# A change to a kernel

A Trainium2 kernel in Tile for eight cores. Each change is traced through the code before it is run; then its result is given, and at the end why.

## The inputs

From the reference program:

~~~python
kernel_name = 'mk_flamingo_gated_d1_seqx_r2_3cc987'
~~~

The reference program's inputs, by name, type and shape, before any split over the cores:

~~~text
x: bfloat16 [8, 512, 1024]
ctx_2048: bfloat16 [8, 512, 1024]
g_xattn: bfloat16 [1]
g_ffn: bfloat16 [1]
L0_xattn_time_decay: bfloat16 [1024]
L0_xattn_time_first: bfloat16 [1024]
L0_ffn_w1: bfloat16 [4096, 1024]
L0_ffn_b1: bfloat16 [4096]
L0_ffn_w2: bfloat16 [1024, 4096]
L0_ffn_b2: bfloat16 [1024]
~~~

## The kernel

This version passes the check below.

~~~python
import math
from contextlib import ExitStack
from concourse import mybir
from concourse.libnrt import PhysicalAddress, get_dma_mask_from_physical, logical_to_physical_core_id
from concourse.masks import make_identity
F = mybir.dt.float32
FR = mybir.dt.float32r
B = mybir.dt.bfloat16
H = mybir.dt.float16
ACT = mybir.ActivationFunctionType
OP = mybir.AluOpType
AX = mybir.AxisListType.X
ENG = mybir.EngineType
EIGHT = ("core_a", "core_b", "hbm")
GROUPS = [list(range(8))]
MAGIC = 1536.0
QMAX = 127.0
C28 = 28.0 * math.log(2.0)
NEG = -1.0e30
def input_shard_spec():
    return {
        "x": (EIGHT, None, None),
        "ctx_2048": (EIGHT, None, None),
        "L0_ffn_w1": (EIGHT, None),
        "L0_ffn_w2": (EIGHT, None),
    }
def kernel(tc, ins, outs):
    nc = tc.nc
    with nc.allow_low_precision(reason="float32r, fp16 and bf16 intermediates"):
        with tc.manual_schedule(engines={ENG.PE, ENG.DVE, ENG.Activation}):
            _body(tc, nc, ins, outs[0])
def _body(tc, nc, ins, out):
    v, s, g, pe, sy = nc.vector, nc.scalar, nc.gpsimd, nc.tensor, nc.sync
    x_in, c_in = ins["x"][0], ins["ctx_2048"][0]
    w1_in, w2_in = ins["L0_ffn_w1"], ins["L0_ffn_w2"]
    with ExitStack() as st:
        P = st.enter_context(tc.sbuf_pool(name="persist", bufs=1))
        PB = st.enter_context(tc.sbuf_pool(name="pb", bufs=2))
        PS = st.enter_context(tc.psum_pool(name="ps", bufs=2))
        def bank(shape, dt, name, tag):
            return PS.tile(shape, dt, name=name, tag=tag)
        st1 = ExitStack()
        S1 = st1.enter_context(tc.sbuf_pool(name="s1", bufs=1, side="right"))
        R1 = st1.enter_context(tc.sbuf_pool(name="r1", bufs=2, side="right"))
        x = S1.tile([128, 4, 1024], B, name="x")
        ctx = S1.tile([128, 4, 1024], B, name="ctx")
        w1 = P.tile([128, 4, 1024], B, name="w1", tag="W1_3")
        w2 = P.tile([128, 4096], B, name="w2")
        pack = P.tile([48, 128], B, name="pack")
        gb = P.tile([128, 2], B, name="gb")
        b2b = P.tile([128, 1024], B, name="b2b")
        for a in (0, 2, 1, 3):
            sy.dma_start(out=x[:, a, :], in_=x_in[a * 128 : (a + 1) * 128, :])
        s.dma_start(out=gb[:, 0:1], in_=ins["g_xattn"][:].partition_broadcast(128))
        s.dma_start(out=gb[:, 1:2], in_=ins["g_ffn"][:].partition_broadcast(128))
        s.dma_start(out=pack[0:32, :], in_=ins["L0_ffn_b1"].rearrange("(a p) -> a p", p=128))
        s.dma_start(out=pack[32:40, :], in_=ins["L0_xattn_time_decay"].rearrange("(a p) -> a p", p=128))
        s.dma_start(out=pack[40:48, :], in_=ins["L0_xattn_time_first"].rearrange("(a p) -> a p", p=128))
        sy.dma_start(out=w1[:, 0, :], in_=w1_in[0:128, :])
        sy.dma_start(out=ctx[:], in_=c_in.rearrange("(a p) c -> p a c", p=128))
        sy.dma_start(out=w1[:, 1:4, :], in_=w1_in[128:512, :].rearrange("(a p) c -> p a c", p=128))
        sy.dma_start(out=w2[:], in_=w2_in[:, :])
        sy.dma_start(out=b2b[:], in_=ins["L0_ffn_b2"][:].partition_broadcast(128))
        idf = P.tile([128, 128], F, name="idf")
        make_identity(nc, idf[:])
        onf = P.tile([128, 128], F, name="onf")
        g.memset(onf[:], 1.0)
        cst = P.tile([128, 2], F, name="cst")
        g.memset(cst[:, 0:1], MAGIC)
        g.memset(cst[:, 1:2], 1e-5)
        idb = P.tile([128, 128], B, name="idb")
        idh = P.tile([128, 128], H, name="idh")
        idr = P.tile([128, 128], FR, name="idr")
        nir = P.tile([128, 128], FR, name="nir")
        onr = P.tile([128, 128], FR, name="onr")
        mnr = P.tile([128, 128], FR, name="mnr")
        mnb = P.tile([128, 128], B, name="mnb")
        wrm = P.tile([128, 512], B, name="wrm")
        v.tensor_copy(idb[:], idf[:])
        v.tensor_copy(idr[:], idf[:])
        v.tensor_copy(idh[:], idf[:])
        v.tensor_scalar(nir[:], idf[:], -1.0, None, OP.mult)
        v.tensor_copy(onr[:], onf[:])
        v.tensor_scalar(mnr[:], onf[:], 1.0 / 1024, None, OP.mult)
        v.tensor_scalar(mnb[:], onf[:], 1.0 / 1024, None, OP.mult)
        v.memset(wrm[:], 0.0)
        dif = P.tile([128, 129], B, name="dif")
        g.memset(dif[:], 0.0)
        g.affine_select(out=dif[:], in_=dif[:], compare_op=OP.not_equal, fill=1.0, base=0,
                        pattern=[[-1, 129]], channel_multiplier=1)
        g.affine_select(out=dif[:], in_=dif[:], compare_op=OP.not_equal, fill=-1.0, base=1,
                        pattern=[[-1, 129]], channel_multiplier=1)
        S = S1.tile([128, 8, 513], F, name="S")
        g.memset(S[:, :, 0:1], NEG)
        gg = S1.tile([128, 4, 513], F, name="gg")
        g.memset(gg[:, :, 0:1], 0.0)
        def warm(n, tag, after=False):
            if after:
                v.memset(wrm[:, 0:2], 0.0)
            wp = bank([128, 512], F, "wp", tag)
            for i in range(n):
                pe.matmul(wp[:], idb[:], wrm[:], start=True, stop=True, skip_group_check=True)
        th = P.tile([128, 2], F, name="th")
        ngr = S1.tile([128, 128], FR, name="ngr")
        gih = S1.tile([128, 128], H, name="gih")
        s.preload_act_table_set("sigmoid_and_others")
        s.activation(th[:], gb[:], ACT.Tanh)
        s.preload_act_table_set("natural_log_exp_and_others")
        pk = bank([128, 48], B, "pk", "st")
        pe.transpose(pk[:], pack[:], idb[0:48, 0:48])
        prm = P.tile([128, 48], F, name="prm")
        v.tensor_copy(prm[:], pk[:])
        b1c, uc = prm[:, 0:32], prm[:, 40:48]
        wc = P.tile([128, 8], F, name="wc")
        s.activation(wc[:], prm[:, 32:40], ACT.Exp)
        ew = P.tile([128, 8], F, name="ew")
        s.activation(ew[:], wc[:], ACT.Exp, scale=-1.0)
        stats = S1.tile([128, 4, 2, 6], F, name="stats")
        mv = S1.tile([128, 4, 2], F, name="mv")
        rs = S1.tile([128, 4], F, name="rs")
        nm = S1.tile([128, 4], F, name="nm")
        xn = S1.tile([128, 4, 1024], FR, name="xn")
        def rstd1(a):
            s.activation(rs[:, a : a + 1], mv[:, a, 1:2], ACT.Ln, bias=cst[:, 1:2])
            s.activation(rs[:, a : a + 1], rs[:, a : a + 1], ACT.Exp, scale=-0.5)
        def bn(a):
            for j in range(2):
                v.bn_stats(stats[:, a, j, :], x[:, a, j * 512 : (j + 1) * 512])
            v.bn_aggr(mv[:, a, :], stats[:, a].rearrange("p j c -> p (j c)"))
        def xn_pool(a):
            v.scalar_tensor_tensor(nm[:, a : a + 1], mv[:, a, 0:1], -1.0, rs[:, a : a + 1], OP.mult, OP.mult)
            g.tensor_scalar(xn[:, a], x[:, a], rs[:, a : a + 1], nm[:, a : a + 1], OP.mult, OP.add)
        s.activation(xn[:, 2], x[:, 2], ACT.Identity, accum_out=stats[:, 2, 0, 0:1])
        s.activation(xn[:, 2], x[:, 2], ACT.Square, accum_out=stats[:, 2, 0, 1:2])
        bn(0)
        rstd1(0)
        bn(1)
        xn_pool(0)
        rstd1(1)
        v.tensor_scalar(mv[:, 2, 0:1], stats[:, 2, 0, 0:1], 1.0 / 1024, None, OP.mult)
        v.bn_stats(stats[:, 3, 0, :], x[:, 3, 0:512])
        v.tensor_tensor(stats[:, 2, 0, 2:3], mv[:, 2, 0:1], mv[:, 2, 0:1], OP.mult)
        xn_pool(1)
        v.scalar_tensor_tensor(mv[:, 2, 1:2], stats[:, 2, 0, 1:2], 1.0 / 1024, stats[:, 2, 0, 2:3], OP.mult, OP.subtract)
        v.bn_stats(stats[:, 3, 1, :], x[:, 3, 512:1024])
        v.tensor_scalar(mv[:, 2, 1:2], mv[:, 2, 1:2], 0.0, None, OP.max)
        v.bn_aggr(mv[:, 3, :], stats[:, 3].rearrange("p j c -> p (j c)"))
        rstd1(2)
        rstd1(3)
        for a in (2, 3):
            v.tensor_scalar(xn[:, a], x[:, a], mv[:, a, 0:1], rs[:, a : a + 1], OP.subtract, OP.mult)
        sw = P.tile([128, 4, 2], F, name="sw")
        W1 = [P.tile([128, 8, 8, 128], B, name=f"W1_{a}") for a in range(3)] + [None]
        sw1a = P.tile([128, 4, 8, 1], F, name="sw1a")
        wq = {}
        def w1_scale(a):
            v.tensor_reduce(sw[:, a, 0:1], w1[:, a, :], AX, OP.max, apply_absolute_value=True)
            v.tensor_scalar(sw[:, a, 0:1], sw[:, a, 0:1], 1.0 / QMAX, 1e-8, OP.mult, OP.max)
            v.reciprocal(sw[:, a, 1:2], sw[:, a, 0:1])
            wq[a] = q = PB.tile([128, 1024], H, name="q")
            g.tensor_scalar(q[:], w1[:, a], sw[:, a, 1:2], MAGIC, OP.mult, OP.add)
        def q_clamp(a):
            v.tensor_scalar(wq[a][:], wq[a][:], MAGIC - QMAX, MAGIC + QMAX, OP.max, OP.min)
        def q_tr(a, tag):
            tp = bank([128, 8, 128], H, "tp", tag)
            for k in range(8):
                pe.transpose(tp[:, k], wq[a][:, k * 128 : (k + 1) * 128], idh[:])
            wq[a] = tp
        def gather(dst, src, dst2=None, src2=None):
            outs = [dst] + ([dst2] if dst2 is not None else [])
            with tc.collective(replica_groups=GROUPS, shared_outs=outs, sems=1) as cc:
                i = 0
                if dst2 is not None:
                    i += cc.remote_dma_broadcast_einops(dst2, src2, remote_sem=cc.sems[0], repeat="R p f -> S p R f")
                i += cc.remote_dma_broadcast_einops(dst, src, remote_sem=cc.sems[0], repeat="R p f -> S p R f")
                cc.wait_inc(cc.sems[0], i, acquire=outs)
        def q_evac(a):
            wt = PB.tile([128, 8, 128], B, name="wt")
            v.tensor_scalar(wt[:], wq.pop(a)[:], MAGIC, None, OP.subtract)
            return wt
        def w1_send(a):
            wt = q_evac(a)
            if a == 3:
                W1[3] = P.tile([128, 8, 8, 128], B, name="W1_3", tag="W1_3")
            gather(W1[a][:].rearrange("p r k f -> p r (k f)"), wt[:].rearrange("p k f -> p (k f)"),
                   sw1a[:, a], sw[:, a, 0:1])
        def emit_k(ps, c, more):
            for a in range(4):
                pe.matmul(ps[:, a * 128 : (a + 1) * 128], xn[:, a, c * 128 : (c + 1) * 128], idr[:],
                          start=(a == 0), stop=(a == 3 and not more), skip_group_check=True)
        nkm = S1.tile([128, 8], F, name="nkm")
        nbs = S1.tile([128, 8], F, name="nbs")
        bg = S1.tile([128, 8], F, name="bg")
        eks, kps = {}, {}
        def kmat(c):
            kps[c] = kp = bank([128, 512], F, "kp", "k")
            emit_k(kp, c, False)
        def kview(c):
            return xn[:, :, c * 128 : (c + 1) * 128]
        def km(c):
            kp = kps.pop(c)
            v.tensor_reduce(nkm[:, c : c + 1], kp[:], AX, OP.max, negate=True)
            ek = R1.tile([128, 512], F, name="ek", bufs=4)
            s.activation(ek[:], kp[:], ACT.Exp, bias=nkm[:, c : c + 1])
            s.copy(kview(c).bitcast(F), kp[:].rearrange("p (a f) -> p a f", a=4))
            eks[c] = ek
        def sscan(c):
            v.tensor_tensor_scan(S[:, c, 1:513], ew[:, c : c + 1].to_broadcast([128, 512]), eks.pop(c)[:], 0.0,
                                 OP.mult, OP.add)
        def ln(c):
            s.activation(S[:, c, 1:513], S[:, c, 1:513], ACT.Ln, scale=float(2.0**28))
        sss, dvs, xps, dps, pps, sqs, stat, es = {}, {}, {}, {}, {}, {}, {}, {}
        x1 = P.tile([128, 8, 512], FR, name="x1")
        def dpm(c):
            g.tensor_tensor(kview(c).bitcast(F), kview(c).bitcast(F),
                            S[:, c, 0:512].rearrange("p (a f) -> p a f", a=4), OP.subtract)
        def gates(c):
            dp = kview(c).bitcast(F)
            gc = gg[:, c % 4, 1:513].rearrange("p (a f) -> p a f", a=4)
            s.activation(gc, dp, ACT.Sigmoid, bias=bg[:, c : c + 1], scale=-1.0)
            sss[c] = R1.tile([128, 512], F, name="ss", bufs=4)
            s.activation(sss[c][:].rearrange("p (a f) -> p a f", a=4), dp, ACT.Sigmoid, bias=nbs[:, c : c + 1], scale=-1.0)
        def dvm(c):
            dvs[c] = dv = bank([128, 512], F, "dv", "dv")
            for a in range(4):
                n = 129 if a < 3 else 128
                pe.matmul(dv[:, a * 128 : a * 128 + n], ctx[:, a, c * 128 : (c + 1) * 128], dif[:, 0:n],
                          start=(a == 0), stop=(a == 3), skip_group_check=True)
        def xpm(c):
            xps[c] = xp = bank([128, 512], F, "xp", ("xp", "xp", "k", "k")[c % 4])
            n = 0
            for a in range(4):
                for lhs, rhs in ((x, idb), (ctx, gih)):
                    pe.matmul(xp[:, a * 128 : (a + 1) * 128], lhs[:, a, c * 128 : (c + 1) * 128], rhs[:],
                              start=(n == 0), stop=False, skip_group_check=True)
                    n += 1
        def escan(c):
            es[c] = e = R1.tile([128, 512], F, name="e", bufs=3)
            v.tensor_tensor_scan(e[:], gg[:, c % 4, 0:512], dvs.pop(c)[:], 0.0, OP.mult, OP.add)
        def ppm(c):
            pps[c] = pp = R1.tile([128, 512], FR, name="pp")
            eng = g if c in POOL_PP else v
            eng.tensor_tensor(pp[:], es.pop(c)[:], sss.pop(c)[:], OP.mult)
        def xfm(c):
            pe.matmul(xps[c][:], ngr[:], pps.pop(c)[:], start=False, stop=True, skip_group_check=True)
        def x1c(c):
            xp = xps.pop(c)
            sqs[c] = sq = R1.tile([128, 512], B, name="sq")
            if c >= 6:
                s.activation(sq[:], xp[:], ACT.Square)
            s.copy(x1[:, c], xp[:])
            if c < 6:
                g.tensor_tensor(sq[:], x1[:, c].bitcast(F), x1[:, c].bitcast(F), OP.mult)
        def stats2(c):
            if c == 0:
                stat[0] = bank([128, 512], F, "sm", "st")
                stat[1] = bank([128, 512], F, "sq_ps", "st")
            pe.matmul(stat[0][:], mnr[:], x1[:, c], start=(c == 0), stop=(c == 7), skip_group_check=True)
            pe.matmul(stat[1][:], mnb[:], sqs.pop(c)[:], start=(c == 0), stop=(c == 7), skip_group_check=True)
        POOL_PP = ()
        v.tensor_scalar(gih[:], idf[:], th[:, 0:1], None, OP.mult)
        v.tensor_scalar(ngr[:], idf[:], th[:, 0:1], -1.0, OP.mult, OP.mult)
        kmat(0)
        kmat(1)
        for c in range(8):
            km(c)
            if c + 2 < 8:
                kmat(c + 2)
            if c >= 1:
                sscan(c - 1)
                ln(c - 1)
                dpm(c - 1)
            if c == 2:
                xpm(0)
                dvm(0)
            if c == 3:
                xpm(1)
                dvm(1)
            if c == 6:
                warm(3, "st", True)
        warm(3, "st", True)
        sscan(7)
        ln(7)
        v.scalar_tensor_tensor(nbs[:], uc, C28, nkm[:], OP.add, OP.add)
        v.scalar_tensor_tensor(bg[:], wc[:], C28, nkm[:], OP.add, OP.add)
        v.tensor_scalar(nbs[:], nbs[:], -1.0, None, OP.mult)
        v.tensor_scalar(bg[:], bg[:], -1.0, None, OP.mult)
        warm(8, "st", True)
        s.preload_act_table_set("sigmoid_and_others")
        dpm(7)
        for i in range(11):
            if i < 8:
                gates(i)
            if 3 <= i:
                x1c(i - 3)
            if i < 8:
                escan(i)
            if 1 <= i < 7:
                dvm(i + 1)
                xpm(i + 1)
            if i >= 4:
                stats2(i - 4)
            if 1 <= i < 9:
                ppm(i - 1)
                xfm(i - 1)
            if i == 8:
                s.preload_act_table_set("natural_log_exp_and_others")
        ZT = ("xp", "xp", "dv", "dv", "k", "st", "k", "st")
        zs = {}
        def z_a(c):
            zs[c] = zp = bank([128, 512], F, "zp", ZT[c])
            pe.matmul(zp[:], idr[:], x1[:, c], start=True, stop=False, skip_group_check=True)
        w1_scale(0)
        z_a(0)
        z_a(1)
        stats2(7)
        w1_scale(1)
        z_a(2)
        z_a(3)
        rst = S1.tile([128, 512], F, name="rst")
        m2 = R1.tile([128, 512], F, name="m2", tag="e", bufs=3)
        nmr = S1.tile([1, 512], FR, name="nmr")
        s.activation(m2[:], stat[0][:], ACT.Square)
        s.mul(nmr[:], stat[0][0:1, :], -1.0)
        v.tensor_tensor(rst[:], stat[1][:], m2[:], OP.subtract)
        v.tensor_scalar(rst[:], rst[:], 0.0, 1e-5, OP.max, OP.add)
        q_clamp(0)
        q_tr(0, "k")
        w1_send(0)
        z_a(4)
        am = S1.tile([128, 8], F, name="am")
        xh = S1.tile([128, 8, 512], F, name="xh", tag="S")
        azs = {}
        def absz(c):
            if c >= 5:
                z_a(c)
            pe.matmul(zs[c][:], onr[0:1, :], nmr[:], start=False, stop=True, skip_group_check=True)
            azs[c] = az = R1.tile([128, 512], F, name="az", tag="ek", bufs=4)
            s.activation(az[:], zs[c][:], ACT.Abs)
        absz(0)
        absz(1)
        s.activation(rst[:], rst[:], ACT.Ln)
        s.activation(rst[:], rst[:], ACT.Exp, scale=-0.5)
        for c in range(8):
            if c >= 2:
                absz(c)
            az = azs.pop(c)
            v.tensor_tensor_reduce(az[:], az[:], rst[:], 1.0, 0.0, OP.mult, OP.max, am[:, c : c + 1])
        z0 = R1.tile([128, 512], F, name="z0", tag="e", bufs=3)
        s.copy(z0[:], zs[4][:])
        zc = {4: z0}
        for c in (7, 6, 5):
            zc[c] = R1.tile([128, 512], F, name="zc", tag="ss", bufs=4)
            s.copy(zc[c][:], zs[c][:])
            g.tensor_tensor(xh[:, c], zc[c][:], rst[:], OP.mult)
        def scale_send(cols, name, tag):
            loc = P.tile([128, 1], F, name=name + "l")
            v.tensor_reduce(loc[:], cols, AX, OP.max)
            bp = bank([128, 128], F, "bp", tag)
            pe.matmul(bp[:], loc[:].to_broadcast([128, 128]), idf[:], start=True, stop=True)
            v.tensor_reduce(loc[:], bp[:], AX, OP.max)
            al = P.tile([128, 8, 1], F, name=name + "a")
            gather(al[:], loc[:])
            return al
        def scale_recv(al, name):
            sc = P.tile([128, 2], F, name=name + "s")
            v.tensor_reduce(sc[:, 0:1], al[:].rearrange("p r f -> p (r f)"), AX, OP.max)
            v.tensor_scalar(sc[:, 0:1], sc[:, 0:1], 1.0 / QMAX, 1e-8, OP.mult, OP.max)
            v.reciprocal(sc[:, 1:2], sc[:, 0:1])
            return sc
        def xhm(c):
            v.tensor_tensor(xh[:, c], zc.get(c, zs[c])[:], rst[:], OP.mult)
        s.preload_act_table_set("gelu_and_others")
        al = scale_send(am[:], "gx", "k")
        for c in range(5):
            xhm(c)
        q_clamp(1)
        q_tr(1, "xp")
        warm(14, "k")
        sx = scale_recv(al, "gx")
        xq = P.tile([128, 8, 512], B, name="xq")
        ssc = P.tile([128, 4, 8], F, name="ssc")
        def xq_a(eng, c, n):
            t = R1.tile([128, 2, 512], H, name="xq16", tag="ss", bufs=4)[:, 0:n]
            if eng is s:
                s.activation(t, xh[:, c : c + n], ACT.Identity, bias=cst[:, 0:1], scale=sx[:, 1:2])
            else:
                eng.tensor_scalar(t, xh[:, c : c + n], sx[:, 1:2], MAGIC, OP.mult, OP.add)
            return t, c, n
        def xq_b(t, c, n):
            v.tensor_scalar(t, t, MAGIC - QMAX, MAGIC + QMAX, OP.max, OP.min)
        def xq_c(t, c, n):
            v.tensor_scalar(xq[:, c : c + n], t, MAGIC, None, OP.subtract)
        t0 = xq_a(v, 0, 1)
        t1 = xq_a(s, 1, 1)
        xq_b(*t0)
        t2 = xq_a(v, 2, 1)
        xq_c(*t0)
        t3 = xq_a(s, 3, 1)
        xq_b(*t2)
        xq_b(*t1)
        xq_c(*t2)
        xq_c(*t1)
        t6 = xq_a(s, 6, 2)
        xq_b(*t3)
        t4 = xq_a(v, 4, 2)
        xq_c(*t3)
        xq_b(*t4)
        xq_c(*t4)
        xq_b(*t6)
        xq_c(*t6)
        w1_send(1)
        st1.close()
        S2 = st.enter_context(tc.sbuf_pool(name="s2", bufs=1, side="right"))
        R2 = st.enter_context(tc.sbuf_pool(name="r2", bufs=2, side="right"))
        HT = [S2.tile([128, 8, 512], F, name="h0")]
        hm = P.tile([128, 32], F, name="hm")
        order = [(a, r) for a in range(4) for r in range(8)]
        TAGS = ("k", "dv", "xp", "st")
        def mm1(group):
            pss = [bank([128, 512], F, "mm", TAGS[idx % 4]) for idx in group]
            for k in range(8):
                for idx, ps in zip(group, pss):
                    a, r = order[idx]
                    pe.matmul(ps[:], W1[a][:, r, k, :], xq[:, k, :], start=(k == 0), stop=(k == 7))
            for idx, ps in zip(group, pss):
                a, r = order[idx]
                it = r * 4 + a
                if r == 0:
                    v.tensor_scalar(ssc[:, a], sw1a[:, a, :, 0], sx[:, 0:1], None, OP.mult)
                    if a:
                        HT.append(P.tile([128, 8, 512], F, name=f"h{a}", tag=f"W1_{a - 1}"))
                s.activation(HT[a][:, r], ps[:], ACT.Gelu, bias=b1c[:, it : it + 1], scale=ssc[:, a, r : r + 1])
                v.tensor_reduce(hm[:, idx : idx + 1], HT[a][:, r], AX, OP.max, apply_absolute_value=True)
        sw2 = P.tile([128, 6], F, name="sw2")
        frow = S2.tile([128, 8, 128], F, name="frow")
        W2 = S2.tile([128, 4, 8, 8, 128], B, name="W2")
        xb = [S2.tile([128, 1024], B, name=f"xb{a}") for a in range(2)]
        def w2_part(a):
            v.tensor_reduce(sw2[:, a : a + 1], w2[:, a * 1024 : (a + 1) * 1024], AX, OP.max, apply_absolute_value=True)
        def w2_scale():
            v.tensor_reduce(sw2[:, 4:5], sw2[:, 0:4], AX, OP.max)
            v.tensor_scalar(sw2[:, 4:5], sw2[:, 4:5], 1.0 / QMAX, 1e-8, OP.mult, OP.max)
            v.reciprocal(sw2[:, 5:6], sw2[:, 4:5])
        rows = {}
        def w2_dg():
            rows[0] = dg = P.tile([128, 128], F, name="dg", tag="dg")
            v.tensor_scalar(dg[:], idf[:], sw2[:, 4:5], None, OP.mult)
        def w2_row(tag):
            rows[1] = bp = bank([128, 128], F, "bp", tag)
            pe.matmul(bp[:], onf[:], rows[0][:], start=True, stop=True)
        def w2_row2():
            row = P.tile([128, 128], F, name="row", tag="dg")
            v.tensor_copy(row[:], rows[1][:])
            gather(frow[:], row[:])
        def w2_q(a):
            wq[4 + a] = q = PB.tile([128, 1024], H, name="q")
            g.tensor_scalar(q[:], w2[:, a * 1024 : (a + 1) * 1024], sw2[:, 5:6], MAGIC, OP.mult, OP.add)
        def w2_send(a):
            wt = q_evac(4 + a)
            gather(W2[:, a].rearrange("p r k f -> p r (k f)"), wt[:].rearrange("p k f -> p (k f)"))
        def b2s():
            v.tensor_scalar(b2b[:], b2b[:], th[:, 1:2], None, OP.mult)
        def xbt(a, j, tag):
            if len(xb) == a:
                xb.append(PB.tile([128, 1024], B, name=f"xb{a}", tag="q"))
            tp = bank([128, 4, 128], FR, "tpx", tag)
            for c in range(4):
                pe.transpose(tp[:, c], x1[:, j * 4 + c, a * 128 : (a + 1) * 128], idr[:])
            v.tensor_tensor(xb[a][:, j * 512 : (j + 1) * 512], tp[:].bitcast(F).rearrange("p c f -> p (c f)"),
                            b2b[:, j * 512 : (j + 1) * 512], OP.add)
        side = {
            3: lambda t: w1_scale(2),
            5: lambda t: (q_clamp(2), w1_scale(3)),
            7: lambda t: (q_tr(2, t), q_clamp(3)),
            8: lambda t: (w1_send(2), w2_part(0)),
            9: lambda t: (q_tr(3, t), w2_part(1)),
            10: lambda t: (w1_send(3), w2_part(2)),
            11: lambda t: (w2_part(3), w2_scale(), w2_q(0)),
            12: lambda t: (w2_q(1), w2_dg(), b2s()),
            13: lambda t: q_clamp(4),
            14: lambda t: (q_clamp(5), w2_row(t)),
            15: lambda t: (q_tr(4, t), w2_row2()),
            16: lambda t: (w2_send(0), w2_q(2)),
            17: lambda t: q_tr(5, t),
            18: lambda t: (w2_send(1), w2_q(3), q_clamp(6)),
            20: lambda t: (q_tr(6, t), q_clamp(7)),
            21: lambda t: w2_send(2),
            22: lambda t: q_tr(7, t),
            23: lambda t: w2_send(3),
        }
        for n in range(6):
            side[24 + n] = lambda t, n=n: xbt(n // 2, n % 2, t)
        mm1(range(0, 4))
        side[3](None)
        for idx in range(4, 32):
            mm1((idx,))
            if idx in side:
                side[idx](TAGS[(idx + 1) % 4])
        warm(8, "st")
        al2 = scale_send(hm[:], "gh", "k")
        for n in range(6, 8):
            xbt(n // 2, n % 2, TAGS[n // 2])
        warm(10, "st")
        sh = scale_recv(al2, "gh")
        hq = [HT[i // 8][:, i % 8].bitcast(B)[:, 0:512] for i in range(32)]
        h16 = {}
        def hq_a(i):
            h16[i] = t = R2.tile([128, 512], H, name="h16", bufs=4)
            if i % 4 == 0:
                v.tensor_scalar(t[:], HT[i // 8][:, i % 8], sh[:, 1:2], MAGIC, OP.mult, OP.add)
            else:
                s.activation(t[:], HT[i // 8][:, i % 8], ACT.Identity, bias=cst[:, 0:1], scale=sh[:, 1:2])
        def hq_b(i):
            v.tensor_scalar(h16[i][:], h16[i][:], MAGIC - QMAX, MAGIC + QMAX, OP.max, OP.min)
        def hq_c(i):
            v.tensor_scalar(hq[i], h16.pop(i)[:], MAGIC, None, OP.subtract)
        for i in range(33):
            if i < 32:
                hq_a(i)
                hq_b(i)
            if i == 0:
                hq_c(0)
            elif i > 1:
                hq_c(i - 1)
        frow2 = frow[:].rearrange("p r f -> p (r f)")
        v.tensor_scalar(frow2, frow2, th[:, 1:2], sh[:, 0:1], OP.mult, OP.mult)
        O = P.tile([128, 8, 512], B, name="O", tag="w2")
        pieces = [(a, j * 512, 512) for a in range(4) for j in range(2)]
        pieces[7:] = [(3, 512, 256), (3, 768, 256)]
        of = [n * 512 for n in range(8)] + [7 * 512 + 256]
        Of = O[:].rearrange("p n f -> p (n f)")
        def evac(n, ps):
            a, h0, w = pieces[n]
            tmp = PB.tile([128, 512], F, name="tmp", tag="wt")
            v.tensor_tensor(tmp[:, 0:w], ps[:], frow2[:, h0 : h0 + w], OP.mult)
            v.tensor_tensor(Of[:, of[n] : of[n] + w], tmp[:, 0:w], xb[a][:, h0 : h0 + w], OP.add)
        def product(ns):
            pss = [bank([128, pieces[n][2]], F, "mm", TAGS[n % 4]) for n in ns]
            for idx in range(32):
                ag, rg = order[idx]
                it = rg * 4 + ag
                for n, ps in zip(ns, pss):
                    a, h0, w = pieces[n]
                    pe.matmul(ps[:], hq[idx][:, a * 128 : (a + 1) * 128],
                              W2[:, it // 8, h0 // 128 : (h0 + w) // 128, it % 8, :],
                              start=(idx == 0), stop=(idx == 31))
            for n, ps in zip(ns, pss):
                evac(n, ps)
        def to_root(cc, sems, ns, evs, first):
            for arm in tc.SwitchCoreId([ENG.Pool, ENG.SP], n=256):
                me = arm.logical % 8
                top = logical_to_physical_core_id(arm.logical - me, arm.node_id_4, trn_type="TRN2")
                if me:
                    pa = PhysicalAddress.from_phys(top, node_id=arm.node_id_4)
                    mask = get_dma_mask_from_physical(int(arm) % 128, top)
                    for n, sem in zip(ns, sems):
                        cc.remote_dma(evs[n][:, me, :], Of[:, of[n] : of[n] + pieces[n][2]], remote_sem=sem,
                                      pid=pa.pnc, routing_id=pa.rid, dma_engine_mask=mask)
                else:
                    if first:
                        cc.wait_entry_barrier(synchronizes=[evs[ns[0]]])
                    senders = [logical_to_physical_core_id(arm.logical + r, arm.node_id_4, trn_type="TRN2")
                               for r in range(1, 8)]
                    total = sum(bin(get_dma_mask_from_physical(p, top)).count("1") for p in senders)
                    for n, sem in zip(ns, sems):
                        a, h0, w = pieces[n]
                        rows = slice(a * 128, (a + 1) * 128)
                        sy.dma_start(out=out[0, rows, h0 : h0 + w], in_=Of[:, of[n] : of[n] + w])
                        cc.wait_inc(sem, total, acquire=[evs[n]])
                        sy.dma_start(out=out[1:8, rows, h0 : h0 + w].rearrange("r p c -> p r c"), in_=evs[n][:, 1:8, :])
        def ev_pair(tag, ws):
            e = P.tile([128, 8192], B, name="ev", tag=tag)
            at, res = 0, []
            for w in ws:
                res.append(e[:, at : at + 8 * w].rearrange("p (r f) -> p r f", r=8))
                at += 8 * w
            return res
        product((0, 1, 2, 3))
        evs = dict(enumerate(ev_pair("W1_3", (512, 512)) + ev_pair("x1", (512, 512))))
        with tc.collective(replica_groups=GROUPS, shared_outs=[evs[n] for n in range(4)], sems=5) as cc:
            passed = cc.remote_sem_update_broadcast(cc.sems[4]).ins
            to_root(cc, cc.sems[:4], range(4), evs, False)
            cc.wait_inc(cc.sems[4], passed.remote_sem_inc(), acquire=[evs[0]])
        ev2 = ev_pair("W1_3", (512, 512)) + ev_pair("x1", (512, 256, 256))
        evs.update({4 + i: e for i, e in enumerate(ev2)})
        with tc.collective(replica_groups=GROUPS, shared_outs=ev2, sems=5) as cc:
            for n in range(4, 9):
                product((n,))
                to_root(cc, cc.sems[n - 4 : n - 3], (n,), evs, n == 4)
~~~

## The check

Each version is built for the chip and then run in the instruction-level simulator with its race detector on. The run must end, and the outputs must be finite and agree with the reference within bounds. A version can fail by a data race, a semaphore race, a deadlock, NaN or inf, wrong values, a read of memory that it has not written, or a refusal by the build. The simulator fills memory that was never written with NaN and refuses most reads of bytes that still belong to an earlier tile. Tile gives a tile its slot at its first write; tiles of one tag take their slots in the order in which the code first writes them, while other ready work may be reordered; a deadlock over slots is found when the kernel is built.

## Change 1, to the kernel above

~~~diff
--- before.py
+++ after.py
@@ -51,11 +51,11 @@
         b2b = P.tile([128, 1024], B, name="b2b")
         for a in (0, 2, 1, 3):
             sy.dma_start(out=x[:, a, :], in_=x_in[a * 128 : (a + 1) * 128, :])
-        s.dma_start(out=gb[:, 0:1], in_=ins["g_xattn"][:].partition_broadcast(128))
-        s.dma_start(out=gb[:, 1:2], in_=ins["g_ffn"][:].partition_broadcast(128))
-        s.dma_start(out=pack[0:32, :], in_=ins["L0_ffn_b1"].rearrange("(a p) -> a p", p=128))
-        s.dma_start(out=pack[32:40, :], in_=ins["L0_xattn_time_decay"].rearrange("(a p) -> a p", p=128))
-        s.dma_start(out=pack[40:48, :], in_=ins["L0_xattn_time_first"].rearrange("(a p) -> a p", p=128))
+        sy.dma_start(out=gb[:, 0:1], in_=ins["g_xattn"][:].partition_broadcast(128))
+        sy.dma_start(out=gb[:, 1:2], in_=ins["g_ffn"][:].partition_broadcast(128))
+        sy.dma_start(out=pack[0:32, :], in_=ins["L0_ffn_b1"].rearrange("(a p) -> a p", p=128))
+        sy.dma_start(out=pack[32:40, :], in_=ins["L0_xattn_time_decay"].rearrange("(a p) -> a p", p=128))
+        sy.dma_start(out=pack[40:48, :], in_=ins["L0_xattn_time_first"].rearrange("(a p) -> a p", p=128))
         sy.dma_start(out=w1[:, 0, :], in_=w1_in[0:128, :])
         sy.dma_start(out=ctx[:], in_=c_in.rearrange("(a p) c -> p a c", p=128))
         sy.dma_start(out=w1[:, 1:4, :], in_=w1_in[128:512, :].rearrange("(a p) c -> p a c", p=128))
@@ -65,9 +65,10 @@
         make_identity(nc, idf[:])
         onf = P.tile([128, 128], F, name="onf")
         g.memset(onf[:], 1.0)
-        cst = P.tile([128, 2], F, name="cst")
+        cst = P.tile([128, 4], F, name="cst")
         g.memset(cst[:, 0:1], MAGIC)
-        g.memset(cst[:, 1:2], 1e-5)
+        g.memset(cst[:, 1:2], -0.5)
+        g.memset(cst[:, 2:3], -MAGIC)
         idb = P.tile([128, 128], B, name="idb")
         idh = P.tile([128, 128], H, name="idh")
         idr = P.tile([128, 128], FR, name="idr")
@@ -104,51 +105,53 @@
         ngr = S1.tile([128, 128], FR, name="ngr")
         gih = S1.tile([128, 128], H, name="gih")
         s.preload_act_table_set("sigmoid_and_others")
-        s.activation(th[:], gb[:], ACT.Tanh)
-        s.preload_act_table_set("natural_log_exp_and_others")
         pk = bank([128, 48], B, "pk", "st")
         pe.transpose(pk[:], pack[:], idb[0:48, 0:48])
         prm = P.tile([128, 48], F, name="prm")
         v.tensor_copy(prm[:], pk[:])
         b1c, uc = prm[:, 0:32], prm[:, 40:48]
         wc = P.tile([128, 8], F, name="wc")
-        s.activation(wc[:], prm[:, 32:40], ACT.Exp)
         ew = P.tile([128, 8], F, name="ew")
-        s.activation(ew[:], wc[:], ACT.Exp, scale=-1.0)
         stats = S1.tile([128, 4, 2, 6], F, name="stats")
         mv = S1.tile([128, 4, 2], F, name="mv")
         rs = S1.tile([128, 4], F, name="rs")
         nm = S1.tile([128, 4], F, name="nm")
         xn = S1.tile([128, 4, 1024], FR, name="xn")
-        def rstd1(a):
-            s.activation(rs[:, a : a + 1], mv[:, a, 1:2], ACT.Ln, bias=cst[:, 1:2])
-            s.activation(rs[:, a : a + 1], rs[:, a : a + 1], ACT.Exp, scale=-0.5)
+        ve = S1.tile([128, 4], F, name="ve")
         def bn(a):
             for j in range(2):
                 v.bn_stats(stats[:, a, j, :], x[:, a, j * 512 : (j + 1) * 512])
             v.bn_aggr(mv[:, a, :], stats[:, a].rearrange("p j c -> p (j c)"))
-        def xn_pool(a):
-            v.scalar_tensor_tensor(nm[:, a : a + 1], mv[:, a, 0:1], -1.0, rs[:, a : a + 1], OP.mult, OP.mult)
-            g.tensor_scalar(xn[:, a], x[:, a], rs[:, a : a + 1], nm[:, a : a + 1], OP.mult, OP.add)
+            v.tensor_scalar(ve[:, a : a + 1], mv[:, a, 1:2], 0.0, 1e-5, OP.max, OP.add)
+        def rstd1(a):
+            g.tensor_tensor(rs[:, a : a + 1], ve[:, a : a + 1], cst[:, 1:2], OP.pow)
+        def nmean(a):
+            g.tensor_scalar(nm[:, a : a + 1], mv[:, a, 0:1], rs[:, a : a + 1], -1.0, OP.mult, OP.mult)
         s.activation(xn[:, 2], x[:, 2], ACT.Identity, accum_out=stats[:, 2, 0, 0:1])
         s.activation(xn[:, 2], x[:, 2], ACT.Square, accum_out=stats[:, 2, 0, 1:2])
         bn(0)
         rstd1(0)
+        nmean(0)
+        g.tensor_scalar(xn[:, 0], x[:, 0], rs[:, 0:1], nm[:, 0:1], OP.mult, OP.add)
         bn(1)
-        xn_pool(0)
         rstd1(1)
+        nmean(1)
         v.tensor_scalar(mv[:, 2, 0:1], stats[:, 2, 0, 0:1], 1.0 / 1024, None, OP.mult)
+        s.activation(th[:], gb[:], ACT.Tanh)
         v.bn_stats(stats[:, 3, 0, :], x[:, 3, 0:512])
         v.tensor_tensor(stats[:, 2, 0, 2:3], mv[:, 2, 0:1], mv[:, 2, 0:1], OP.mult)
-        xn_pool(1)
+        v.bn_stats(stats[:, 3, 1, :], x[:, 3, 512:1024])
         v.scalar_tensor_tensor(mv[:, 2, 1:2], stats[:, 2, 0, 1:2], 1.0 / 1024, stats[:, 2, 0, 2:3], OP.mult, OP.subtract)
-        v.bn_stats(stats[:, 3, 1, :], x[:, 3, 512:1024])
-        v.tensor_scalar(mv[:, 2, 1:2], mv[:, 2, 1:2], 0.0, None, OP.max)
         v.bn_aggr(mv[:, 3, :], stats[:, 3].rearrange("p j c -> p (j c)"))
+        v.tensor_scalar(ve[:, 2:4], mv[:, 2:4, 1], 0.0, 1e-5, OP.max, OP.add)
         rstd1(2)
         rstd1(3)
+        s.activation(xn[:, 1], x[:, 1], ACT.Identity, bias=nm[:, 1:2], scale=rs[:, 1:2])
         for a in (2, 3):
             v.tensor_scalar(xn[:, a], x[:, a], mv[:, a, 0:1], rs[:, a : a + 1], OP.subtract, OP.mult)
+        s.preload_act_table_set("natural_log_exp_and_others")
+        s.activation(wc[:], prm[:, 32:40], ACT.Exp)
+        s.activation(ew[:], wc[:], ACT.Exp, scale=-1.0)
         sw = P.tile([128, 4, 2], F, name="sw")
         W1 = [P.tile([128, 8, 8, 128], B, name=f"W1_{a}") for a in range(3)] + [None]
         sw1a = P.tile([128, 4, 8, 1], F, name="sw1a")
@@ -174,12 +177,15 @@
                     i += cc.remote_dma_broadcast_einops(dst2, src2, remote_sem=cc.sems[0], repeat="R p f -> S p R f")
                 i += cc.remote_dma_broadcast_einops(dst, src, remote_sem=cc.sems[0], repeat="R p f -> S p R f")
                 cc.wait_inc(cc.sems[0], i, acquire=outs)
-        def q_evac(a):
+        def q_evac(a, act=False):
             wt = PB.tile([128, 8, 128], B, name="wt")
-            v.tensor_scalar(wt[:], wq.pop(a)[:], MAGIC, None, OP.subtract)
+            if act:
+                s.activation(wt[:], wq.pop(a)[:], ACT.Identity, bias=cst[:, 2:3])
+            else:
+                v.tensor_scalar(wt[:], wq.pop(a)[:], MAGIC, None, OP.subtract)
             return wt
-        def w1_send(a):
-            wt = q_evac(a)
+        def w1_send(a, act=False):
+            wt = q_evac(a, act)
             if a == 3:
                 W1[3] = P.tile([128, 8, 8, 128], B, name="W1_3", tag="W1_3")
             gather(W1[a][:].rearrange("p r k f -> p r (k f)"), wt[:].rearrange("p k f -> p (k f)"),
@@ -246,8 +252,10 @@
         def x1c(c):
             xp = xps.pop(c)
             sqs[c] = sq = R1.tile([128, 512], B, name="sq")
-            if c >= 6:
+            if c == 6:
                 s.activation(sq[:], xp[:], ACT.Square)
+            if c == 7:
+                v.tensor_tensor(sq[:], xp[:], xp[:], OP.mult)
             s.copy(x1[:, c], xp[:])
             if c < 6:
                 g.tensor_tensor(sq[:], x1[:, c].bitcast(F), x1[:, c].bitcast(F), OP.mult)
@@ -288,7 +296,7 @@
         warm(8, "st", True)
         s.preload_act_table_set("sigmoid_and_others")
         dpm(7)
-        for i in range(11):
+        for i in range(9):
             if i < 8:
                 gates(i)
             if 3 <= i:
@@ -303,20 +311,25 @@
             if 1 <= i < 9:
                 ppm(i - 1)
                 xfm(i - 1)
-            if i == 8:
-                s.preload_act_table_set("natural_log_exp_and_others")
         ZT = ("xp", "xp", "dv", "dv", "k", "st", "k", "st")
         zs = {}
         def z_a(c):
             zs[c] = zp = bank([128, 512], F, "zp", ZT[c])
             pe.matmul(zp[:], idr[:], x1[:, c], start=True, stop=False, skip_group_check=True)
+        x1c(6)
+        x1c(7)
+        s.preload_act_table_set("natural_log_exp_and_others")
         w1_scale(0)
+        stats2(5)
         z_a(0)
         z_a(1)
+        stats2(6)
         stats2(7)
         w1_scale(1)
         z_a(2)
         z_a(3)
+        z_a(4)
+        q_clamp(0)
         rst = S1.tile([128, 512], F, name="rst")
         m2 = R1.tile([128, 512], F, name="m2", tag="e", bufs=3)
         nmr = S1.tile([1, 512], FR, name="nmr")
@@ -324,10 +337,6 @@
         s.mul(nmr[:], stat[0][0:1, :], -1.0)
         v.tensor_tensor(rst[:], stat[1][:], m2[:], OP.subtract)
         v.tensor_scalar(rst[:], rst[:], 0.0, 1e-5, OP.max, OP.add)
-        q_clamp(0)
-        q_tr(0, "k")
-        w1_send(0)
-        z_a(4)
         am = S1.tile([128, 8], F, name="am")
         xh = S1.tile([128, 8, 512], F, name="xh", tag="S")
         azs = {}
@@ -341,9 +350,12 @@
         absz(1)
         s.activation(rst[:], rst[:], ACT.Ln)
         s.activation(rst[:], rst[:], ACT.Exp, scale=-0.5)
+        q_tr(0, "k")
         for c in range(8):
             if c >= 2:
                 absz(c)
+            if c == 3:
+                w1_send(0, True)
             az = azs.pop(c)
             v.tensor_tensor_reduce(az[:], az[:], rst[:], 1.0, 0.0, OP.mult, OP.max, am[:, c : c + 1])
         z0 = R1.tile([128, 512], F, name="z0", tag="e", bufs=3)
@@ -372,7 +384,7 @@
             v.tensor_tensor(xh[:, c], zc.get(c, zs[c])[:], rst[:], OP.mult)
         s.preload_act_table_set("gelu_and_others")
         al = scale_send(am[:], "gx", "k")
-        for c in range(5):
+        for c in range(3):
             xhm(c)
         q_clamp(1)
         q_tr(1, "xp")
@@ -391,24 +403,32 @@
             v.tensor_scalar(t, t, MAGIC - QMAX, MAGIC + QMAX, OP.max, OP.min)
         def xq_c(t, c, n):
             v.tensor_scalar(xq[:, c : c + n], t, MAGIC, None, OP.subtract)
-        t0 = xq_a(v, 0, 1)
-        t1 = xq_a(s, 1, 1)
-        xq_b(*t0)
-        t2 = xq_a(v, 2, 1)
-        xq_c(*t0)
-        t3 = xq_a(s, 3, 1)
-        xq_b(*t2)
-        xq_b(*t1)
-        xq_c(*t2)
-        xq_c(*t1)
-        t6 = xq_a(s, 6, 2)
-        xq_b(*t3)
-        t4 = xq_a(v, 4, 2)
-        xq_c(*t3)
-        xq_b(*t4)
-        xq_c(*t4)
-        xq_b(*t6)
-        xq_c(*t6)
+        a7 = xq_a(v, 7, 1)
+        a6 = xq_a(s, 6, 1)
+        xq_b(*a7)
+        a0 = xq_a(v, 0, 1)
+        xq_c(*a7)
+        a5 = xq_a(s, 5, 1)
+        xq_b(*a0)
+        xq_b(*a6)
+        xq_c(*a0)
+        xq_c(*a6)
+        xhm(3)
+        a1 = xq_a(s, 1, 1)
+        xq_b(*a5)
+        xhm(4)
+        xq_c(*a5)
+        a3 = xq_a(s, 3, 1)
+        xq_b(*a1)
+        a2 = xq_a(v, 2, 1)
+        xq_c(*a1)
+        a4 = xq_a(s, 4, 1)
+        xq_b(*a2)
+        xq_b(*a3)
+        xq_c(*a2)
+        xq_c(*a3)
+        xq_b(*a4)
+        xq_c(*a4)
         w1_send(1)
         st1.close()
         S2 = st.enter_context(tc.sbuf_pool(name="s2", bufs=1, side="right"))
@@ -419,10 +439,10 @@
         TAGS = ("k", "dv", "xp", "st")
         def mm1(group):
             pss = [bank([128, 512], F, "mm", TAGS[idx % 4]) for idx in group]
-            for k in range(8):
+            for n, k in enumerate((7, 0, 6, 5, 1, 2, 3, 4)):
                 for idx, ps in zip(group, pss):
                     a, r = order[idx]
-                    pe.matmul(ps[:], W1[a][:, r, k, :], xq[:, k, :], start=(k == 0), stop=(k == 7))
+                    pe.matmul(ps[:], W1[a][:, r, k, :], xq[:, k, :], start=(n == 0), stop=(n == 7))
             for idx, ps in zip(group, pss):
                 a, r = order[idx]
                 it = r * 4 + a
~~~

### Trace

1. The diff, hunk by hunk.
 - The five `gb`/`pack` loads move from the ACT queue to SP.
 - `cst` grows to 4 columns: MAGIC, -0.5, -MAGIC, and one unwritten.
 - LayerNorm 1: `rstd1` becomes a Pool `pow`, `ve` [128,4] is new, `nmean` runs on Pool, `xn[:, 1]` moves to ACT, and the Tanh, `wc` and `ew` activations move later.
 - `q_evac`/`w1_send` gain an ACT form.
 - `x1c(7)` squares on DVE.
 - The loop shrinks to 9 trips, with its tail written out and reordered. `z_a(4)` and `q_clamp(0)` move earlier, `q_tr(0)` and `w1_send(0)` later.
 - `xhm(3)` and `xhm(4)` move into a reordered quantization sequence of eight single-chunk `xq16` tiles.
 - `mm1` takes k in the order 7,0,6,5,1,2,3,4.

2. Loads. The SP copies write the same bytes of `gb` and `pack`: rows 0:32, 32:40 and 40:48. The transpose of `pack` and the Tanh of `gb` still depend on them through Tile. No other line relied on the ACT queue.

3. `cst`. Does anything still read column 1 as 1e-5? Its only reader was the Ln in `rstd1`, which is removed. `rst` adds the immediate 1e-5. Column 0 keeps MAGIC, column 2 feeds the new evacuation, and column 3 has no reader.

4. LayerNorm 1. `bn(0)` and `bn(1)` write `ve[:, 0]` and `ve[:, 1]` before `rstd1` reads them. `ve[:, 2:4]` is written from `mv[:, 2:4, 1]`, shape [128,2], after the scalar_tensor_tensor that fills `mv[:, 2, 1]` and the `bn_aggr` that fills `mv[:, 3]`. The base is at least 1e-5, so `pow` with -0.5 stays finite. All operands are in SBUF, which Pool can reach. The Trainium skill does not say whether Pool supports `pow` in a two-tensor instruction; that remains a small unknown.

5. ACT order there: Identity and Square of row 2, Tanh, Identity of row 1, then the Exp pair. Row 1 waits on Pool's `rs` and `nm`, which wait on DVE's `bn(1)`. DVE reaches `bn(1)` after `prm`, which waits on PE, DMA and, through `idb`, Pool's earlier `make_identity`, none of them behind `bn(1)`, so no cycle forms. `th`, `wc` and `ew` are all written before their readers `gih`, `bg` and `sscan(0)`. Row 1 computes `x*rs + nm` with nm = -mean*rs, as the Pool form did.

6. Loop trips. At i=3, `x1c(0)` runs; at i=8, `x1c(5)`, `stats2(4)`, `ppm(7)` and `xfm(7)`. The tail then gives `x1c(6)`, `x1c(7)`, `stats2(5)`, two `z_a`, `stats2(6)` and `stats2(7)`. Every chunk is covered once, and the stop at c=7 remains last.

7. Tag `sq`, two slots. `sq7` is now coded ahead of `stats2(5)`, which frees `sq5`. Can DVE stall for ever? `stats2(5)` on PE follows `xfm(7)`, whose `pp` DVE wrote earlier, and needs `x1[5]` from ACT and `sq5` from Pool. None of these waits on the later DVE work. PE proceeds, and `sq7` gets its slot.

8. Operands of the new square: `v.tensor_tensor(sq[:], xp[:], xp[:], OP.mult)`. Here `xp = xps.pop(7)`, a tile from `bank(...)` with tag "k", hence PSUM. Both tensor inputs therefore come from PSUM. The Trainium skill's "PSUM — Partial Sum Buffer" page allows a VectorE instruction at most one tensor input from PSUM; a second is read as zeros, silently, on the chip. Neither exception on that page fits: this is no pointer scalar and no MATCH_VALUE_LOAD pair. The former line was an ACT Square with one PSUM input, and chunks 0 to 5 square from `x1` in SBUF. The operand breaks a hardware rule.

9. If it is not refused, what follows? With zeros, `sq7` is all 0, and `stat[1]` lacks one eighth of the second-moment channels. `rst` is then too large by about 1/sqrt(7/8), roughly 7 percent for evenly spread channels. That scales the FFN input, and the values stay finite.

10. Tag "k", two slots, order now `xp6`, `xp7`, `z4`, `tp`, `z6`. `z4` takes a slot freed by `x1c(6)` or `x1c(7)`, and `tp` takes the other. `z4` lives until `s.copy(z0[:], zs[4][:])`, after `absz(7)`. `z6` needs the slot of `tp`, freed by the ACT evacuation at c=3, ahead of `absz(6)`'s Abs in ACT order. Slots come from a free pool, so `z6` can take it. Tag "st": `z5` and `z7` follow the reads of `stat[0]` and `stat[1]`, all earlier.

11. ACT evacuation: fp16 integers near 1536 are exact, the fp32 add of -1536 is exact, and values within ±127 fit bf16. PSUM input and SBUF output are legal for ACT. `wq[0]` is the `tp` tile by then, since `q_tr(0)` precedes the loop.

12. Quantization. Tag "ss", four slots: `zc7`, `zc6` and `zc5` hold three and are freed by Pool's `xh` products. `a7` takes the fourth; `a6`, `a0` and `a5` take the freed ones. `a1` needs a slot freed by `xq_c(*a7)`, which DVE reaches before it needs `a1`. Before `a3`, the slots of a7, a0, a6 and a5 are all freed. The last, `a4`, finds room after `xq_c(*a1)`. `a3` on ACT waits for `xhm(3)` and `a4` for `xhm(4)`, both earlier on DVE. Chunks 7,6,0,5,1,3,2,4 cover 0 to 7 once. `q_tr(1, "xp")` needs z0 and z1 released by `xhm(0)` and `xhm(1)`, which precede it.

13. `mm1`: start at n=0 with k=7 and stop at n=7 with k=4. The sum is the same set of products, one group per bank.

14. Weighing. Slots, orders and ranges hold; the definite fault is the DVE product with two PSUM inputs in `x1c(7)`, met on every schedule. A builder that checks operand rules would refuse it. One that does not would give a finite but wrong variance, or a simulator without the limit would compute correctly. The Pool `pow` adds a little to the chance of refusal. The forecast is a refusal at build, with wrong values next.

Verdict before the run: the build refuses it (chance of passing: 24 in 100).

### Result

The version was refused by the build.

~~~text
AssertionError: tensor_tensor: in0 and in1 cannot both be in PSUM; an instruction reads at most one non-scalar input from PSUM (copy one to SBUF first)
~~~

## Trying a fix

Step 8 found this fault: the asserted `tensor_tensor` is the new `v.tensor_tensor(sq[:], xp[:], xp[:], OP.mult)` in `x1c(7)`, whose `in0` and `in1` are both the PSUM tile `xp`. Squaring the SBUF copy in `x1[:, 7]` cures it and keeps the square on DVE.

~~~diff
--- before.py
+++ after.py
@@ -255,7 +255,7 @@
             if c == 6:
                 s.activation(sq[:], xp[:], ACT.Square)
+            s.copy(x1[:, c], xp[:])
             if c == 7:
-                v.tensor_tensor(sq[:], xp[:], xp[:], OP.mult)
-            s.copy(x1[:, c], xp[:])
+                v.tensor_tensor(sq[:], x1[:, c].bitcast(F), x1[:, c].bitcast(F), OP.mult)
             if c < 6:
                 g.tensor_tensor(sq[:], x1[:, c].bitcast(F), x1[:, c].bitcast(F), OP.mult)
~~~

Both inputs of the square now lie in SBUF, with the operands that Pool uses for chunks 0 to 5. DVE newly waits for the ACT copy, which needs `xfm(7)` and no later DVE work. The slot of `sq7` still comes from `stats2(5)`, which PE can reach without it. The refusal may have hidden a later fault, in the slots of tags `k` and `ss` above all; the Pool `pow` was traced before the refused line and was not refused. A pass is likely. Chance of passing: 85 in 100.

The patched version was refused by the build.

~~~text
[INTERNAL_ERROR] [NCC_INLA001] Unhandled exception with message: === BIR verification failed ===
Reason: Instruction output is consumed by FP32r matmult I-230 but is not rounded to FP32r
Instruction: I-242
Opcode: TensorCopy
Instruction Source: (TensorCopy: I-242)Source Kernel "test_kernel:timed_kernel"File "kernel.py",line 211
~~~

### A second try, on top of the first

The first fault is gone: the assertion no longer appears, and another refusal that it hid now shows. TensorCopy `I-242`, at line 211, is by line count `s.copy(kview(c).bitcast(F), ...)` in `km`. It stores plain `F` into `xn`, an `FR` tile that `emit_k` feeds to the matmuls, `I-230` likely among them. In program order each chunk is copied only after its matmul, and this line passed before the change. The repair must keep unrounded values out of `xn`. Rounding the copy alone would leave the same slip in `dpm`. A separate `F` tile cures both and keeps `xn[:, 1]` on ACT; the slot of `W1_0` is idle until `w1_send(0)`.

~~~diff
--- before.py
+++ after.py
@@ -202,6 +202,7 @@
             kps[c] = kp = bank([128, 512], F, "kp", "k")
             emit_k(kp, c, False)
+        kd = P.tile([128, 8, 512], F, name="kd", tag="W1_0")
         def kview(c):
-            return xn[:, :, c * 128 : (c + 1) * 128]
+            return kd[:, c].rearrange("p (a f) -> p a f", a=4)
         def km(c):
             kp = kps.pop(c)
@@ -209,5 +210,5 @@
             ek = R1.tile([128, 512], F, name="ek", bufs=4)
             s.activation(ek[:], kp[:], ACT.Exp, bias=nkm[:, c : c + 1])
-            s.copy(kview(c).bitcast(F), kp[:].rearrange("p (a f) -> p a f", a=4))
+            s.copy(kview(c), kp[:].rearrange("p (a f) -> p a f", a=4))
             eks[c] = ek
         def sscan(c):
@@ -219,8 +220,8 @@
         x1 = P.tile([128, 8, 512], FR, name="x1")
         def dpm(c):
-            g.tensor_tensor(kview(c).bitcast(F), kview(c).bitcast(F),
+            g.tensor_tensor(kview(c), kview(c),
                             S[:, c, 0:512].rearrange("p (a f) -> p a f", a=4), OP.subtract)
         def gates(c):
-            dp = kview(c).bitcast(F)
+            dp = kview(c)
             gc = gg[:, c % 4, 1:513].rearrange("p (a f) -> p a f", a=4)
             s.activation(gc, dp, ACT.Sigmoid, bias=bg[:, c : c + 1], scale=-1.0)
~~~

After the patch every writer of `xn` stores `FR`, so neither the copy nor `dpm` can feed an unrounded value to its matmuls. `kd` takes 8 x 512 x 4 = 16384 bytes per partition, exactly the size of `W1_0`, so no space is added. Its last reader, `gates(7)`, precedes `w1_send(0)`, whose collective must wait for the slot as `W1_3` does after `w1`. The risks are that slot handover and another refusal still hidden. Chance of passing: 76 in 100.

The patched version passed the check.

The run confirms that the two patches together pass the build and the simulator; the patched version was not run on a chip. No unrounded value now enters `xn`. In program order no matmul read one before the second patch either, since `km(c)` copies chunk c only after `kmat(c)`; that patch therefore gives the verifier separate storage to judge, and the values that the matmuls read stay the same. The price is that `W1_0` cannot receive its broadcast before `gates(7)` has read `kd`.

## Why change 1 failed

Two rules decide the case. A VectorE instruction may take at most one tensor input from PSUM, as the PSUM page of the Trainium skill states. Before change 1 these lines kept it: chunks 6 and 7 were squared by an ACT Square with a single input, and the other chunks from `x1` in SBUF.

The second rule comes from the verifier's message: what an FP32r matmul consumes must have been written rounded to FP32r. `xn` served both as the `FR` operand of `emit_k` and, through `.bitcast(F)`, as storage for plain fp32. The kernel before change 1 did this too and passed, and each chunk was overwritten only after its own matmuls, so what made the verifier object here is not settled by the runs. Keeping `F` data in `kd` removes the mixed use.

On a chip. The build refuses this version, so no program exists and nothing reaches a chip.

The trace in hindsight. The forecast of a refusal at build was right, and step 8 decided it. Step 9 describes zeros and a second moment that lacks one eighth of the channels; that was conditional on the build accepting the operand, and it was not run.

Step 14 weighs only the PSUM operand and the Pool `pow`. The trace did not look at which writers of `xn` round, and the first try showed a second refusal there.

No slot count for tag "ss" in step 12 fails. One clause of that step asks too much: it says that `q_tr(1, "xp")` needs z0 and z1 released, but its `tp` tile takes only one of the two "xp" slots, so one release is enough. Nothing turns on this, because `xhm(0)` and `xhm(1)` both precede it.

The patched version settles the doubt over Pool `pow` in step 4 for the build and simulator, and the slot questions in steps 10 and 12. It settles step 7's question too, with DVE still the writer of `sq7`, though from `x1` instead of `xp`.

To carry over. When an elementwise operation on a matmul result moves from ScalarE to a two-input VectorE instruction, trace both inputs to their pools: a square written as a product of one PSUM tile with itself counts as two PSUM inputs. Where a tile feeds FP32r matmuls, look also for writers that store plain fp32 into it through a bitcast: the verifier may refuse one even when it follows the matmuls in program order, though the kernel before change 1 passed with such writers.
